# A change to a kernel

A Trainium2 kernel in raw Bass. Each change is traced through the code before it is run; then its result is given, and at the end why.

## The inputs

From the reference program:

~~~python
kernel_name = 'mk_adaln_ffn_d1_seqx_r4_5651e8'
_drawn_inputs = setup_inputs
def setup_inputs(seed: int=0):
    np.random.seed(seed)
    _w = jnp.asarray
    def _rec_inputs():
        import jax
        import jax.numpy as jnp
        _rk = jax.random.key(seed)
        x = 7.22e-05 + 1 * jax.random.normal(jax.random.fold_in(_rk, 1), (8, 512, 256), jnp.float32)
        _lenS = 512 - jax.random.randint(jax.random.fold_in(_rk, 7), (8,), 0, max(1, 512 // 4) + 1, jnp.int32)
        _lenS2 = 512 - jax.random.randint(jax.random.fold_in(_rk, 8), (8,), 0, max(1, 512 // 4) + 1, jnp.int32)
        cond_2048 = 0.997298 + 0.498944 * jax.random.normal(jax.random.fold_in(_rk, 11), (8, 512), jnp.float32)
        return (x, cond_2048)
    x, cond_2048 = _rec_inputs()
    def _L0_cond_setup():
        import jax, jax.numpy as jnp
        import numpy as np
        EPS_IN = 1e-05
        EPS_DM = 1e-08
        def _dcoef(weight, style):
            return jax.lax.rsqrt(jnp.einsum('oi,bi->bo', jnp.square(weight), jnp.square(style)) + EPS_DM)
        key = jax.random.key(seed)
        ks = jax.random.split(key, 7)
        B, S, H = (8, 256, 256)
        lim = 1.0 / np.sqrt(H)
        u = lambda k, shp: jax.random.uniform(k, shp, jnp.float32, -lim, lim)
        return {'x': jax.random.normal(ks[0], (B, S, H), jnp.float32), 'q_weight': u(ks[1], (H, H)), 'k_weight': u(ks[2], (H, H)), 'v_weight': u(ks[3], (H, H)), 'w_weight': u(ks[4], (H, H)), 'u_weight': u(ks[5], (H, H)), 'styles': jax.random.normal(ks[6], (B, 2 * H), jnp.float32) * 0.5 + 1.0, 'num_heads': 16}
    _L0_cond_all = _L0_cond_setup()
    _L0_cond_in = {k: v for k, v in _L0_cond_all.items() if k in ('q_weight', 'k_weight', 'v_weight', 'w_weight', 'u_weight')}
    del _L0_cond_all
    def _L0_ffn_setup():
        import jax, jax.numpy as jnp
        import numpy as np
        INT8_MAX = 127.0
        def _absmax_scale(x, axes):
            amax = jnp.max(jnp.abs(x), axis=axes, keepdims=True)
            return jnp.maximum(amax, 1e-12) / INT8_MAX
        key = jax.random.key(seed)
        k1, k2 = jax.random.split(key)
        lhs = jax.random.normal(k1, (4, 2048, 256), dtype=jnp.float32)
        rhs = jax.random.normal(k2, (256, 256), dtype=jnp.float32)
        return {'lhs': lhs, 'rhs': rhs}
    _L0_ffn_all = _L0_ffn_setup()
    _L0_ffn_in = {k: v for k, v in _L0_ffn_all.items() if k in ('rhs',)}
    del _L0_ffn_all
    return {'x': x, 'cond_2048': cond_2048, 'L0_cond_q_weight': _L0_cond_in['q_weight'], 'L0_cond_k_weight': _L0_cond_in['k_weight'], 'L0_cond_v_weight': _L0_cond_in['v_weight'], 'L0_cond_w_weight': _L0_cond_in['w_weight'], 'L0_cond_u_weight': _L0_cond_in['u_weight'], 'L0_ffn_rhs': _L0_ffn_in['rhs']}
def setup_inputs(seed=0):
    import zlib
    import numpy as np
    out = dict(_drawn_inputs(seed))
    spreads = {}
    factors = {}
    for name, (base, spread) in spreads.items():
        noise = np.random.default_rng([zlib.crc32(name.encode()), seed]).standard_normal(out[name].shape)
        drawn = base * np.exp(spread * noise) if base else spread * noise
        out[name] = jnp.asarray(drawn.astype(out[name].dtype))
    for name, factor in factors.items():
        out[name] = (out[name] * factor).astype(out[name].dtype)
    return out
~~~

## The kernel

This version passes the check below. Parts that the changes do not touch are left out, as marked.

~~~python
from contextlib import ExitStack
import concourse.bass as bass
from concourse import mybir
F32 = mybir.dt.float32
F32R = mybir.dt.float32r
BF16 = mybir.dt.bfloat16
I32 = mybir.dt.int32
ALU = mybir.AluOpType
ACT = mybir.ActivationFunctionType
AX = mybir.AxisListType
P = 128
INT8_MAX = 127.0
MAGIC = 1.5 * 2.0 ** 23
EPS_NORM, EPS_DEMOD, EPS_AMAX = 1e-5, 1e-8, 1e-12
SAFE_SCORE = 60.0
Q_PARTS = (0, 0, 1)
K_PARTS = (0, 1, 0)
PART_PRODUCTS = ((0, 0), (0, 1), (1, 0))
WQ, WK, WV, WW, WU = range(5)
class Tally:
    def __init__(self):
        self.count = 0
# ... lines 23 to 32 left out
                [("v", a, 0), ("rhs", 0, 2)]]
    if t == last:
        return [[("v", t, 1), ("v", t, 2)],
                [("v", t, 3), ("yqt", y, 1)],
                [("y", z, 0), ("ffn", y, 0), ("ffn", y, 1)],
                [("y", z, 1)],
                [("yqt", z, 0)],
                [("yqt", z, 1)],
                [("ffn", z, 0), ("ffn", z, 1)],
                [("y", t, 0), ("y", t, 1)]]
    ffn = [[("ffn", y, n)] if y >= 0 else [] for n in range(2)]
    return [[("v", t, 1), ("v", t, 2)],
            [("v", t, 3), ("xt", a, 0), ("xt", a, 1)] + ([("yqt", y, 1)] if y >= 0 else []),
            [("y", z, 0)] + ffn[0],
            [("q", a, 0), ("k", a, 0)],
            [("q", a, 1), ("k", a, 1)],
            [("y", z, 1), ("norms", a, 0)],
            ffn[1] + [("fold", a, 0)],
            [("v", a, 0), ("yqt", z, 0)]]
def adaln_ffn_kernel(nc, x, cond, wq, wk, wv, ww, wu, rhs, out):
    B, S, H = x.shape
    NH, D = 16, H // 16
    KT = S // P
    HC = H // P
    G = NH // 4
    HG = P // D
    NB = len(Q_PARTS)
    BIAS = NB * D
    ROWS = BIAS + 2
    HALF = P // 2
    NP = NH // 2
    GP = NP // HC
    DV = 32
    ROUNDS = G * KT
    UNITS = 2 * ROUNDS
    SUPER = ROUNDS // 2
    RING = 3
    NW = 3
    M_USES = NH * KT + 1
    STACK = 2 * 2 * NB * 16
    SHIFT = 2 * 2 * 16
    ORDER = [("cond", 0, 0), ("sums", 0, 0), ("xt", 0, 0), ("xt", 0, 1), ("sums", 0, 1), ("norms", 0, 0), ("fold", 0, 0),
             ("rows", 0, 0), ("rows", 0, 1)]
    PROLOGUE_USES = len(ORDER)
    for t in range(B):
        for fill in step_fills(t, B - 1):
            ORDER += fill
    USE = {key: n for n, key in enumerate(ORDER)}
    assert len(USE) == len(ORDER)
    zero_dram = nc.dram_tensor("zero_dram", (2, NP, S), F32).ap()
    rows_dram = nc.dram_tensor("rows_dram", (B, 3, H), F32).ap()
    ctx = ExitStack()
    with ctx:
        def sb(name, shape, dt=F32):
            return ctx.enter_context(nc.sbuf_tensor(name, shape, dt))
        def sem(name):
            return ctx.enter_context(nc.semaphore(name))
        ident = sb("ident", [P, P])
        ones = sb("ones", [P, P])
        head_ones = sb("head_ones", [P, 32], BF16)
        half = sb("half", [P, 1])
        wv_nat = sb("wv_nat", [P, HC, H])
        ww_t = sb("ww_t", [P, HC, H])
        wu_t = sb("wu_t", [P, HC, H])
        table = sb("table", [P, 1])
        first_batch = sb("first_batch", [B, P])
        qk_w = sb("qk_w", [P, 2, 2, HC, H], F32R)
        vs_w = sb("vs_w", [P, 2, HC, 2 * H], F32R)
        rhs_q = sb("rhs_q", [P, HC, H], BF16)
        rhs_amax = sb("rhs_amax", [P, HC])
        rhs_scale = sb("rhs_scale", [P, HC])
        rhs_inv = sb("rhs_inv", [P, HC])
        rhs_scale_row = sb("rhs_scale_row", [P, H])
        cond_t = sb("cond_t", [P, 2 * HC, B])
        cond_sq = sb("cond_sq", [P, 2 * HC, B])
        demod = sb("demod", [P, 5 * HC, B])
        demod_sum = sb("demod_sum", [P, 5 * HC, B])
        demod_t = sb("demod_t", [P, 5 * HC, B])
        cols = sb("cols", [P, B, 4])
        x_sb = sb("x_sb", [P, KT, H])
        rows = sb("rows", [P, 4, H])
        stats = sb("stats", [P, KT, 6])
        mv = sb("mv", [P, KT, 2])
        var_eps = sb("var_eps", [P, KT])
        rstd = sb("rstd", [P, KT])
        x_t = sb("x_t", [P, 2, HC, S], F32R)
        parts = sb("parts", [P, 4, 2, S], F32R)
        squares = sb("squares", [P, 4, S], BF16)
        norm_max = sb("norm_max", [P, 1])
# ... lines 122 to 133 left out
        probs = sb("probs", [P, RING, 4, S])
        in_half = sb("in_half", [P, 2])
        o_raw = sb("o_raw", [P, S])
        den = sb("den", [P, S])
        den_t = sb("den_t", [P, S])
        inv_den = sb("inv_den", [P, S // DV, 2])
        inv_t = den_t
        HALF_S = S // 2
        o_n = sb("o_n", [P, 2, S])
        probs_flat = probs[:, :, :, :].rearrange("p r j t -> p (r j t)")
        w_sq = probs_flat[:, 0:5 * HC * H].rearrange("p (m c i) -> p m c i", m=5, c=HC)
        zero_rows = probs_flat[0:2 * NP, 5 * HC * H:5 * HC * H + S]
        cond_nat = probs_flat[0:B, 5 * HC * H + S:5 * HC * H + S + 2 * H]
        y_q = sb("y_q", [P, KT, H])
        x_res = sb("x_res", [P, KT, H])
        res = sb("res", [P, KT, H])
        amax = sb("amax", [P, KT])
        y_scale = sb("y_scale", [P, 2, KT])
        y_inv = sb("y_inv", [P, KT])
        demod_rows = o_n[:, :, :].rearrange("p k h -> p (k h)")[0:B, 0:3 * H].rearrange(
            "b (m o) -> b m o", m=3)
        y_qt = sb("y_qt", [P, HC, S], BF16)
        y_int = sb("y_int", [P, KT, H], BF16)
        ident_b = sb("ident_b", [P, P], BF16)
        by_two = [y_q[:, :, :].rearrange("p (m c) i -> p m c i", m=2),
                  x_res[:, :, :].rearrange("p (m c) i -> p m c i", m=2)]
        w_nat = [by_two[0][:, 0, :, :], by_two[0][:, 1, :, :], wv_nat[:, :, :], by_two[1][:, 0, :, :], by_two[1][:, 1, :, :]]
        rhs_nat = res[:, 0:HC, :]
        rhs_t = skip[:, 1, 0:HC, :]
        rhs_diag = skip[:, 1, HC, :].rearrange("p (c o) -> p c o", c=HC)
        scores = ctx.enter_context(nc.psum_tensor("scores", [P, 4, S], F32))
        o_acc = ctx.enter_context(nc.psum_tensor("o_acc", [P, S], F32))
        work = ctx.enter_context(nc.psum_tensor("work", [P, NW, S], F32))
        def first_bank(m):
            return scores[:, m, :] if m < 4 else o_acc[:, :]
        w_loaded = [sem(f"w_loaded{m}") for m in range(5)]
        rhs_loaded, cond_loaded = sem("rhs_loaded"), sem("cond_loaded")
        first_x = [sem(f"first_x{i}") for i in range(2)]
        rows_stored, rows_loaded, style_loaded = sem("rows_stored"), sem("rows_loaded"), sem("style_loaded")
        x_loaded, res_loaded, pool_stored = sem("x_loaded"), sem("res_loaded"), sem("pool_stored")
        stack_loaded = [sem(f"stack_loaded{g}") for g in range(HC)]
        shift_loaded = sem("shift_loaded")
        zero_loaded = [sem(f"zero_loaded{par}") for par in range(2)]
        pool_setup, const_ready = sem("pool_setup"), sem("const_ready")
        k_cleared = sem("k_cleared")
        q_cleared = [sem(f"q_cleared{par}") for par in range(2)]
        demod_summed, root_ready, demod_ready = sem("demod_summed"), sem("root_ready"), sem("demod_ready")
        weight_ready, w_sq_ready, rhs_ready = sem("weight_ready"), sem("w_sq_ready"), sem("rhs_ready")
        first_rows = sem("first_rows")
        cond_ready, split_hi, split_done = sem("cond_ready"), sem("split_hi"), sem("split_done")
        first_ready, first_hi, wu_ready, ww_ready = sem("first_ready"), sem("first_hi"), sem("wu_ready"), sem("ww_ready")
        cols_ready, demod_rows_ready = sem("cols_ready"), sem("demod_rows_ready")
        work_ready, work_freed = sem("work_ready"), sem("work_freed")
        wvs_ready, wd_ready = sem("wvs_ready"), sem("wd_ready")
        var_ready, rstd_ready, xn_ready, xt_ready = sem("var_ready"), sem("rstd_ready"), sem("xn_ready"), sem("xt_ready")
        hi_ready, low_ready, zero_stored = sem("hi_ready"), sem("low_ready"), sem("zero_stored")
        squares_ready, norms_summed, norms_ready = sem("squares_ready"), sem("norms_summed"), sem("norms_ready")
        flag_ready, fold_ready, v_ready = sem("flag_ready"), sem("fold_ready"), sem("v_ready")
        m_ready, m_freed = sem("m_ready"), sem("m_freed")
        shift_ready, last_stored = sem("shift_ready"), sem("last_stored")
        inverse_ready, demod_step = sem("inverse_ready"), sem("demod_step")
        st_ready, exp_done, pv_done, o_saved = sem("st_ready"), sem("exp_done"), sem("pv_done"), sem("o_saved")
        den_ready = sem("den_ready")
        o_normed, yq_ready, yqt_ready = sem("o_normed"), sem("yq_ready"), sem("yqt_ready")
        last_normed = sem("last_normed")
        res_ready, res_added = sem("res_ready"), sem("res_added")
        last_added, integers_t, product_t = sem("last_added"), sem("integers_t"), sem("product_t")
        dve_step = sem("dve_step")
        unit_ready, half_ready = sem("unit_ready"), sem("half_ready")
        spare = sem("spare")
        block = ctx.enter_context(nc.Block())
        @block.sync
        def _(sp):
            def load_x(a):
                sp.dma_start(x_sb[:, :, :], x[a].rearrange("(k p) h -> p k h", p=P)).then_inc(x_loaded, 16)
                sp.dma_start(rows[:, 0, :], cond[a, 0:H].partition_broadcast(P)).then_inc(style_loaded, 16)
            def load_rows(a):
                sp.dma_start(rows[:, 1:4, :], rows_dram[a].partition_broadcast(P)).then_inc(rows_loaded, 16)
            def load_residual(z):
                sp.dma_start(x_res[:, :, :], x[z].rearrange("(k p) h -> p k h", p=P)).then_inc(res_loaded, 16)
            def wait(semaphore, value):
                sp.wait_ge(semaphore, value)
                sp.sem_inc(spare, 1)
            def zero_shift(par):
                for e in range(2):
                    sp.dma_start(q_stack[e * HALF + BIAS:e * HALF + ROWS, par, :, :].bitcast(F32), zero_dram[:, :, :]
                                 ).then_inc(zero_loaded[par], 16)
            def load_stack(a, n, part):
                g, is_k = n // 2, n % 2
                stack, which = (k_stack, K_PARTS) if is_k else (q_stack, Q_PARTS)
                wait((hi_ready, low_ready)[part], a * 4 + (n + 1))
                for j in range(NB):
                    if which[j] == part:
                        for e in range(2):
                            rows_of = slice(e * HALF + j * D, e * HALF + (j + 1) * D)
                            sp.dma_start(stack[rows_of, a % 2, g * GP:(g + 1) * GP, :].bitcast(F32),
                                         parts[e * HALF:(e + 1) * HALF, n, part, :].bitcast(F32)
                                         ).then_inc(stack_loaded[g], 16)
            def load_shift(a):
                wait(flag_ready, a + 1)
                small = sp.value_load(flag[0:1, 0:1], min_val=0, max_val=1)
                with sp.If(small == 1):
                    sp.sem_inc(shift_loaded, SHIFT)
                with sp.Else():
                    if a >= 2:
                        wait(zero_loaded[a % 2], a // 2 * 32)
                    wait(shift_ready, a + 1)
                    for j in range(2):
                        for e in range(2):
                            row = e * HALF + BIAS + j
                            sp.dma_start(q_stack[row:row + 1, a % 2, :, :].bitcast(F32),
                                         shift[e * NP:(e + 1) * NP, j, :].bitcast(F32)).then_inc(shift_loaded, 16)
                sp.nop()
            first = x[0].rearrange("(k p) h -> p k h", p=P)
            sp.dma_start(x_sb[:, 0:2, :], first[:, 0:2, :]).then_inc(first_x[0], 16)
            sp.dma_start(rows[:, 0, :], cond[0, 0:H].partition_broadcast(P)).then_inc(style_loaded, 16)
            sp.dma_start(x_sb[:, 2:4, :], first[:, 2:4, :]).then_inc(first_x[1], 16)
            sp.wait_ge(w_loaded[WK], 16)
            sp.wait_ge(first_x[0], 16)
            for m, w in ((WV, wv), (WW, ww), (WU, wu)):
                sp.dma_start(w_nat[m], w.rearrange("(c p) i -> p c i", p=P)).then_inc(w_loaded[m], 16)
            sp.dma_start(rhs_nat, rhs.rearrange("(c p) o -> p c o", p=P)).then_inc(rhs_loaded, 16)
            sp.wait_ge(xt_ready, 2)
            load_x(1)
            sp.wait_ge(q_cleared[0], 1)
            load_stack(0, 0, 0)
            load_stack(0, 0, 1)
            sp.wait_ge(k_cleared, 1)
            load_stack(0, 1, 1)
            load_stack(0, 2, 0)
            load_stack(0, 2, 1)
            load_stack(0, 3, 1)
            load_shift(0)
            sp.wait_ge(demod_rows_ready, 1)
            sp.dma_start(rows_dram[:, :, :], demod_rows[:, :, :]).then_inc(rows_stored, 16)
            sp.wait_ge(q_cleared[1], 1)
            sp.wait_ge(k_cleared, 2)
            sp.wait_ge(zero_stored, 16)
            for t in range(B):
                a, y = t + 1, t - 2
                if 2 <= a < B:
                    wait(exp_done, t * UNITS)
                    zero_shift(a % 2)
                if y >= 0:
                    wait(res_added, 2 * y)
                    load_residual(y)
                if a < B:
                    if t == 0:
                        wait(rows_stored, 16)
                    wait(v_ready, a * KT)
                    wait(wd_ready, a)
                    load_rows(a)
                    if a + 1 < B:
                        wait(work_ready, USE[("xt", a, 1)] + 1)
                        load_x(a + 1)
                    for n in range(4):
                        for part in range(2):
                            load_stack(a, n, part)
                    load_shift(a)
            for z in (B - 2, B - 1):
                wait(res_added, 2 * z)
                load_residual(z)
            for i in range(2):
                if i == 0:
                    sp.wait_ge(res_added, 2 * (B - 1) + 1)
                else:
                    sp.wait_ge(last_added, 1)
                sp.dma_start(out[B - 1, 2 * i * P:2 * (i + 1) * P, :].rearrange("(k p) h -> p k h", p=P),
                             res[:, 2 * i:2 * i + 2, :]).then_inc(last_stored, 16)
            sp.wait_ge(last_stored, 32)
            sp.wait_ge(pool_stored, 16 * (B - 1))
        @block.gpsimd
        def _(pool):
            nc.gpsimd.memset(ident[:, :], 0.0).then_inc(pool_setup, 1)
            pool.wait_ge(pool_setup, 1)
            nc.gpsimd.affine_select(out=ident[:, :], in_=ident[:, :], compare_op=ALU.not_equal, fill=1.0, base=0,
                                    pattern=[[-1, P]], channel_multiplier=1).then_inc(const_ready, 1)
            nc.gpsimd.memset(half[:, :], -0.5).then_inc(pool_setup, 1)
            nc.gpsimd.memset(ones[:, :], 1.0).then_inc(const_ready, 1)
            nc.gpsimd.memset(zero_rows, 0.0).then_inc(pool_setup, 1)
            pool.wait_ge(const_ready, 1)
            nc.gpsimd.tensor_copy(ident_b[:, :], ident[:, :]).then_inc(unit_ready, 1)
            nc.gpsimd.memset(first_batch[:, :], 0.0).then_inc(pool_setup, 1)
            pool.wait_ge(pool_setup, 4)
            nc.gpsimd.memset(first_batch[0:1, :], 1.0).then_inc(pool_setup, 1)
            nc.gpsimd.memset(k_stack[:, 0, :, :].bitcast(F32), 1.0).then_inc(k_cleared, 1)
            pool.wait_ge(pool_setup, 5)
            nc.gpsimd.dma_start(zero_dram.rearrange("j h t -> (j h) t"), zero_rows).then_inc(zero_stored, 16)
            nc.gpsimd.memset(v_aug[:, :, :, :], 1.0).then_inc(pool_setup, 1)
            pool.wait_ge(pool_setup, 6)
            def inverse_root(a):
                pool.wait_ge(var_ready, a + 1)
                nc.gpsimd.tensor_tensor(rstd[:, :], var_eps[:, :], half[:, :].broadcast_to([P, KT]), ALU.pow
                                        ).then_inc(rstd_ready, 1)
            def demodulation():
                some = slice(2 * HC, 5 * HC)
                root, square = demod[:, some, :], demod_t[:, some, :]
# ... lines 331 to 345 left out
            def scale_values(a):
                for c in range(HC):
                    last = nc.gpsimd.tensor_scalar(wv_scaled[:, c, :], wv_nat[:, c, :], cols[:, a, 2 + c:3 + c],
                                                   None, ALU.mult)
                last.then_inc(wvs_ready, 1)
            def demodulate_output(b):
                if b == 0:
                    pool.wait_ge(first_rows, 1)
                else:
                    pool.wait_ge(rows_loaded, b * 16)
                for c in range(HC):
                    last = nc.gpsimd.tensor_tensor(w_demod[:, b % 2, c, :], ww_t[:, c, :], rows[:, 2, :], ALU.mult)
                last.then_inc(wd_ready, 1)
            def square(a, n):
                pool.wait_ge(hi_ready, a * 4 + (n + 1))
                nc.gpsimd.tensor_tensor(squares[:, n, :], parts[:, n, 0, :], parts[:, n, 0, :], ALU.mult
                                        ).then_inc(squares_ready, 1)
            def add_residual(z):
                pool.wait_ge(res_loaded, z * 16 + 16)
                for i in range(1 if z == B - 1 else 2):
                    two = slice(2 * i, 2 * i + 2)
                    pool.wait_ge(res_ready, z * 2 + (i + 1))
                    nc.gpsimd.tensor_tensor(res[:, two, :], res[:, two, :], x_res[:, two, :], ALU.add
                                            ).then_inc(res_added, 1)
            def store(z):
                pool.wait_ge(res_added, z * 2 + 2)
                pool.sem_inc(spare, 1)
                nc.gpsimd.dma_start(out[z].rearrange("(k p) h -> p k h", p=P), res[:, :, :]).then_inc(pool_stored, 16)
# ... lines 374 to 403 left out
        def _(act):
            act.dma_start(cond_nat, cond[:, :]).then_inc(cond_loaded, 16)
            for m, w in ((WQ, wq), (WK, wk)):
                act.dma_start(w_nat[m], w.rearrange("(c p) i -> p c i", p=P)).then_inc(w_loaded[m], 16)
            act.wait_ge(const_ready, 2)
            nc.scalar.activation(table[:, :], ones[:, 0:1], ACT.Sqrt)
            def squared(m):
                act.wait_ge(weight_ready, m + 1)
                nc.scalar.activation(w_sq[:, m, :, :], first_bank(m).rearrange("p (c o) -> p c o", c=HC), ACT.Square
                                     ).then_inc(w_sq_ready, 1)
            def rounded(m, dst, done):
                nc.scalar.activation(dst, first_bank(m).rearrange("p (c o) -> p c o", c=HC), ACT.Copy).then_inc(done, 1)
            def roots(chunks, done):
                act.wait_ge(demod_summed, done)
                nc.scalar.activation(demod[:, chunks, :], demod_sum[:, chunks, :], ACT.Sqrt).then_inc(root_ready, 1)
            def first_features(c):
                use = USE[("xt", 0, c)]
                act.wait_ge(work_ready, use + 1)
                nc.scalar.activation(x_t[:, 0, c, :], work[:, use % NW, :], ACT.Copy).then_inc(first_hi, 1)
            squared(WQ)
            squared(WK)
            rounded(WQ, qk_w[:, 0, WQ, :, :], split_hi)
            rounded(WK, qk_w[:, 0, WK, :, :], split_hi)
            roots(slice(0, 2 * HC), 1)
            squared(WV)
            squared(WW)
            squared(WU)
            rounded(WV, vs_w[:, 0, :, 0:H], split_hi)
            first_features(0)
            first_features(1)
            rounded(WU, wu_t[:, :, :], wu_ready)
            rounded(WW, ww_t[:, :, :], ww_ready)
            def high_part(a, n):
                if a == 0:
                    bank = scores[:, n, :]
                    act.wait_ge(first_ready, n + 1)
                    if n == 0:
                        act.wait_ge(cols_ready, 1)
                else:
                    use = USE[("k" if n % 2 else "q", a, n // 2)]
                    bank = work[:, use % NW, :]
                    act.wait_ge(work_ready, use + 1)
                    act.wait_ge(stack_loaded[n // 2], a * STACK)
                scale = cols[:, a, n // 2:n // 2 + 1] if n % 2 == 0 else 1.0
                nc.scalar.activation(parts[:, n, 0, :], bank, ACT.Copy, scale=scale).then_inc(hi_ready, 1)
            def load_first_keys(n, j):
                for e in range(2):
                    rows_of = slice(e * HALF + j * D, e * HALF + (j + 1) * D)
                    act.dma_start(k_stack[rows_of, 0, n // 2 * GP:(n // 2 + 1) * GP, :].bitcast(F32),
                                  parts[e * HALF:(e + 1) * HALF, n, 0, :].bitcast(F32)).then_inc(stack_loaded[n // 2], 16)
            def exponentials(r):
                for u in (2 * r, 2 * r + 1):
                    act.wait_ge(st_ready, u + 1)
                    if u % 2 == 0 and r >= RING:
                        act.wait_ge(pv_done, r - RING + 1)
                    pair = 2 * (u % 2)
                    nc.scalar.activation(probs[:, r % RING, pair:pair + 2, :], scores[:, pair:pair + 2, :],
                                         ACT.Exp).then_inc(exp_done, 1)
            def save_first(pair):
                act.wait_ge(pv_done, KT * (2 * pair + 1))
                if pair > 0:
                    act.wait_ge(o_normed, pair)
                nc.scalar.activation(o_raw[:, :], o_acc[:, :], ACT.Copy, scale=in_half[:, 0:1])
                nc.scalar.activation(den[:, :], o_acc[:, :], ACT.Copy, scale=in_half[:, 1:2]).then_inc(o_saved, 1)
            high_part(0, 0)
            high_part(0, 1)
            act.wait_ge(hi_ready, 2)
            act.wait_ge(k_cleared, 1)
            act.sem_inc(spare, 1)
            load_first_keys(1, 0)
            roots(slice(2 * HC, 5 * HC), 2)
            load_first_keys(1, 2)
            high_part(0, 2)
            high_part(0, 3)
            act.wait_ge(hi_ready, 4)
            act.sem_inc(spare, 1)
            load_first_keys(3, 0)
            load_first_keys(3, 2)
            nc.scalar.activation(table[:, :], ones[:, 0:1], ACT.Exp)
            use = USE[("fold", 0, 0)]
            act.wait_ge(work_ready, use + 1)
            nc.scalar.activation(vs_w[:, 0, :, H:2 * H], work[:, use % NW, :].rearrange("p (c o) -> p c o", c=HC), ACT.Copy
                                 ).then_inc(first_hi, 1)
            act.wait_ge(zero_stored, 16)
            act.wait_ge(half_ready, 1)
            act.sem_inc(spare, 1)
            for t in range(B):
                a = t + 1
                for i in range(SUPER):
                    exponentials(t * ROUNDS + 2 * i)
                    if i in (2, 6):
                        save_first(2 * t + i // 4)
                    exponentials(t * ROUNDS + 2 * i + 1)
                    if a < B:
                        if i == 3:
# ... lines 499 to 503 left out
            for i in range(2):
                act.wait_ge(integers_t, i + 1)
                nc.scalar.activation(y_qt[:, :, 2 * i * P:2 * (i + 1) * P],
                                     scores[:, 2 + i, :].rearrange("p (c t) -> p c t", c=HC), ACT.Copy, bias=-MAGIC
                                     ).then_inc(yqt_ready, 1)
        @block.vector
        def _(dve):
            chain, taken = Tally(), Tally()
            def link(instruction):
                instruction.then_inc(dve_step, 1)
                chain.count += 1
                dve.wait_ge(dve_step, chain.count)
            def ready(*key):
                use = USE[key]
                assert use == taken.count, key
                taken.count += 1
                dve.wait_ge(work_ready, use + 1)
                return work[:, use % NW, :]
            def split(hi, lo, value):
                link(nc.vector.tensor_copy(hi, value))
                link(nc.vector.tensor_tensor(lo, value, hi, ALU.subtract))
            def modulate(a):
                dve.wait_ge(x_loaded, a * 16)
                dve.wait_ge(style_loaded, a * 16 + 16)
                link(nc.vector.tensor_tensor(x_sb[:, :, :], x_sb[:, :, :],
                                             rows[:, 0, :].unsqueeze(1).broadcast_to([P, KT, H]), ALU.mult))
            def measure():
                for k in range(KT):
                    last = nc.vector.bn_stats(stats[:, k, :], x_sb[:, k, :])
                link(last)
                dve.sem_inc(spare, 1)
                for k in range(KT):
                    last = nc.vector.bn_aggr(mv[:, k, :], stats[:, k, :])
                link(last)
                nc.vector.tensor_scalar(var_eps[:, :], mv[:, :, 1], EPS_NORM, None, ALU.add).then_inc(var_ready, 1)
            def normalise_x(a):
                dve.wait_ge(rstd_ready, a + 1)
                for k in range(KT):
                    last = nc.vector.tensor_scalar(x_sb[:, k, :], x_sb[:, k, :], mv[:, k, 0:1], rstd[:, k:k + 1],
                                                   ALU.subtract, ALU.mult)
                last.then_inc(xn_ready, 1)
            def features(a, c):
                split(x_t[:, 0, c, :], x_t[:, 1, c, :], ready("xt", a, c))
                dve.sem_inc(work_freed, 1)
                dve.sem_inc(xt_ready, 1)
            def low_part(a, n):
# ... lines 550 to 552 left out
                if n % 2:
                    nc.vector.tensor_tensor(parts[:, n, 1, :], bank, parts[:, n, 0, :], ALU.subtract
                                            ).then_inc(low_ready, 1)
                else:
                    nc.vector.scalar_tensor_tensor(parts[:, n, 1, :], bank, cols[:, a, g:g + 1],
                                                   parts[:, n, 0, :], ALU.mult, ALU.subtract
                                                   ).then_inc(low_ready, 1)
                if a > 0:
                    dve.wait_ge(low_ready, a * 4 + (n + 1))
                    dve.sem_inc(work_freed, 1)
            def skip_matrix(a):
                bank = ready("fold", a, 0).rearrange("p (c o) -> p c o", c=HC)
                split(vs_w[:, 0, :, H:2 * H], vs_w[:, 1, :, H:2 * H], bank)
                dve.sem_inc(work_freed, 1)
                dve.sem_inc(fold_ready, 1)
# ... lines 568 to 581 left out
            def largest_norms(a):
                dve.wait_ge(norms_summed, a + 1)
                nc.vector.reduce_max(norm_max[:, :], work[:, USE[("norms", a, 0)] % NW, :], AX.X
                                     ).then_inc(norms_ready, 1)
# ... lines 586 to 618 left out
            def add_second(pair):
                dve.wait_ge(pv_done, KT * (2 * pair + 2))
                dve.wait_ge(o_saved, 2 * pair + 1)
                nc.vector.scalar_tensor_tensor(den[:, :], o_acc[:, :], in_half[:, 0:1], den[:, :], ALU.mult, ALU.add
                                               ).then_inc(den_ready, 1)
                nc.vector.scalar_tensor_tensor(o_raw[:, :], o_acc[:, :], in_half[:, 1:2], o_raw[:, :], ALU.mult, ALU.add
                                               ).then_inc(o_saved, 1)
            def invert(pair):
                dve.wait_ge(den_ready, pair + 1)
                link(nc.vector.transpose(den_t[:, :], den[:, :]))
                by_half = den_t[:, :].rearrange("p (b e d) -> p b e d", e=2, d=D)
                for e in range(2):
                    last = nc.vector.reciprocal(inv_den[:, :, 1 - e], by_half[:, :, e, 0])
                link(last)
                link(nc.vector.transpose(inv_t[:, :].rearrange("p (b e d) -> p b e d", e=2, d=D),
                                         inv_den[:, :, :].unsqueeze(3).broadcast_to([P, S // DV, 2, D])))
            def normalise(pair):
                if pair == 0:
                    dve.wait_ge(rows_stored, 16)
                dve.wait_ge(o_saved, 2 * pair + 2)
                if pair < 2 * B - 1:
                    nc.vector.tensor_tensor(o_n[:, pair % 2, :], o_raw[:, :], inv_t[:, :], ALU.mult).then_inc(o_normed, 1)
                else:
                    for i in range(2):
                        tokens = slice(i * HALF_S, (i + 1) * HALF_S)
                        nc.vector.tensor_tensor(o_n[:, pair % 2, tokens], o_raw[:, tokens], inv_t[:, tokens], ALU.mult
                                                ).then_inc(last_normed, 1)
            def add_skip(z, i):
                two = slice(2 * i, 2 * i + 2)
                if z == B - 1:
                    dve.wait_ge(product_t, i + 1)
                    bank = work[:, USE[("y", z, i)] % NW, :]
                else:
                    bank = ready("y", z, i)
                link(nc.vector.tensor_tensor(y_q[:, two, :], bank.rearrange("p (k o) -> p k o", k=2),
                                             skip[:, z % 2, two, :], ALU.add))
                if z < B - 1:
                    dve.sem_inc(work_freed, 1)
# ... lines 657 to 676 left out
            def integers(z, i):
                link(nc.vector.tensor_scalar(y_qt[:, :, 2 * i * P:2 * (i + 1) * P],
                                             ready("yqt", z, i).rearrange("p (c t) -> p c t", c=HC), -INT8_MAX, None,
                                             ALU.max))
                dve.sem_inc(yqt_ready, 1)
                dve.sem_inc(work_freed, 1)
# ... lines 683 to 713 left out
            def right_integers():
                nc.vector.tensor_scalar(rhs_q[:, :, :], ready("rhs", 0, 1).rearrange("p (c o) -> p c o", c=HC), MAGIC,
                                        None, ALU.subtract).then_inc(work_freed, 1)
            def right_scales():
                nc.vector.tensor_copy(rhs_scale_row[:, :], ready("rhs", 0, 2)[:, 0:H]).then_inc(work_freed, 1)
# ... lines 719 to 731 left out
            nc.vector.tensor_tensor(cond_sq[:, :, :], cond_t[:, :, :], cond_t[:, :, :], ALU.mult).then_inc(cond_ready, 1)
            def rest(m, hi, lo, done):
                dve.wait_ge(split_hi, done)
                nc.vector.tensor_tensor(lo, first_bank(m).rearrange("p (c o) -> p c o", c=HC), hi, ALU.subtract
                                        ).then_inc(split_done, 1)
            def sums(i, chunks):
                n = chunks.stop - chunks.start
                link(nc.vector.tensor_scalar(demod_sum[:, chunks, :],
                                             ready("sums", 0, i)[:, 0:n * B].rearrange("p (c b) -> p c b", b=B),
                                             EPS_DEMOD, None, ALU.add))
                dve.sem_inc(work_freed, 1)
                dve.sem_inc(demod_summed, 1)
# ... lines 744 to 783 left out
            with nc.allow_low_precision("only for the bound of the scores"):
                for n in (2, 3):
                    dve.wait_ge(hi_ready, n + 1)
                    nc.vector.tensor_tensor(squares[:, n, :], parts[:, n, 0, :], parts[:, n, 0, :], ALU.mult
                                            ).then_inc(squares_ready, 1)
            low_part(0, 2)
# ... lines 790 to 811 left out
            for t in range(B):
# ... lines 813 to 825 left out
                if t == B - 1:
# ... lines 827 to 839 left out
                    product(z, 1)
                    taken.count += 2
                    break
                features(a, 0)
# ... lines 844 to 866 left out
                if z >= 0:
                    add_skip(z, 1)
                else:
                    right_integers()
                bound_flag(a)
                normalise(2 * t)
                if z >= 0:
                    quantise(z, 1)
                if y >= 0:
                    product(y, 1)
                skip_matrix(a)
                v_and_skip(a, 0)
                row_shift(a)
                if t == 0:
                    right_scales()
                if z >= 0:
                    integers(z, 0)
            add_second(2 * B - 1)
            invert(2 * B - 1)
            normalise(2 * B - 1)
            for i in range(2):
                add_skip(B - 1, i)
                quantise(B - 1, i)
            product(B - 1, 0)
            product(B - 1, 1)
            dve.wait_ge(res_loaded, 16 * B)
            nc.vector.tensor_tensor(res[:, 2:4, :], res[:, 2:4, :], x_res[:, 2:4, :], ALU.add).then_inc(last_added, 1)
        @block.tensor
        def _(pe):
            def transpose(dst, src, rows=P):
                return nc.tensor.transpose(dst, src, ident[0:rows, 0:rows])
            def claim(*key):
                use = USE[key]
                if use >= NW:
                    pe.wait_ge(work_freed, use - NW + 1)
                return work[:, use % NW, :]
            def scores_of(r):
                t, g, kt = r // ROUNDS, r % ROUNDS // KT, r % KT
                if r % ROUNDS == 0 and t >= 2:
                    pe.wait_ge(zero_loaded[t % 2], t // 2 * 32)
                if r % (ROUNDS // HC) == 0:
                    pe.wait_ge(stack_loaded[r % ROUNDS // (ROUNDS // HC)], t * STACK + STACK)
                for u in (2 * r, 2 * r + 1):
                    if u >= 2:
                        pe.wait_ge(exp_done, u - 1)
                    head = 4 * (g // 2) + 2 * (u % 2) + g % 2
                    for e in range(2):
                        top = e * HALF
                        last = nc.tensor.matmul(scores[:, 2 * (u % 2) + e, :],
                                                k_stack[top:top + ROWS, t % 2, head, kt * P:(kt + 1) * P],
                                                q_stack[top:top + ROWS, t % 2, head, :], start=True, stop=True)
                    last.then_inc(st_ready, 1)
            def values_of(r):
                t, g, kt = r // ROUNDS, r % ROUNDS // KT, r % KT
                if g == 0:
                    pe.wait_ge(v_ready, t * KT + kt + 1)
                if kt == 0 and r > 0:
                    pe.wait_ge(o_saved, r // KT)
                pe.wait_ge(exp_done, 2 * r + 2)
                for j in range(4):
                    last = nc.tensor.matmul(o_acc[DV * j:DV * (j + 1), :], v_aug[:, kt, 4 * g + j, :],
                                            probs[:, r % RING, 2 * (j % 2) + j // 2, :], start=(kt == 0), stop=(kt == KT - 1))
                last.then_inc(pv_done, 1)
            def x_transposed(a, c):
                if c == 0:
                    pe.wait_ge(xn_ready, a + 1)
                bank = claim("xt", a, c)
                for k in range(KT):
                    last = transpose(bank[:, k * P:(k + 1) * P], x_sb[:, k, c * P:(c + 1) * P])
                last.then_inc(work_ready, 1)
            def projected(kind, a, g):
                if kind == "q" and g == 0:
                    pe.wait_ge(xt_ready, a * 2 + 2)
                m = WQ if kind == "q" else WK
                if a == 0:
                    pe.wait_ge(split_done, m + 1)
                    if g == 1:
                        pe.wait_ge(split_done, 3)
                        pe.wait_ge(ww_ready, 1)
                    bank, done = scores[:, 2 * g + m, :], first_ready
                else:
                    bank, done = claim(kind, a, g), work_ready
                operands = [(qk_w[:, i, m, c, g * P:(g + 1) * P], x_t[:, j, c, :])
                            for c in range(HC) for i, j in PART_PRODUCTS]
                for n, (lhs, right) in enumerate(operands):
                    last = nc.tensor.matmul(bank, lhs, right, start=(n == 0), stop=(n == len(operands) - 1))
                last.then_inc(done, 1)
            def skip_matrix(a):
                pe.wait_ge(wvs_ready, a + 1)
                if a == 0:
                    pe.wait_ge(wu_ready, 1)
                bank = claim("fold", a, 0)
                for hc in range(HC):
                    for c in range(HC):
                        last = nc.tensor.matmul(bank[:, hc * H:(hc + 1) * H], wv_scaled[:, c, hc * P:(hc + 1) * P],
                                                wu_t[:, c, :], start=(c == 0), stop=(c == HC - 1))
                last.then_inc(work_ready, 1)
            def values(b, k):
                if k == 0:
                    pe.wait_ge(fold_ready, b + 1)
                bank = claim("v", b, k)
                operands = [(x_t[:, i, c, k * P:(k + 1) * P], vs_w[:, j, c, :])
                            for c in range(HC) for i, j in PART_PRODUCTS]
                for n, (lhs, right) in enumerate(operands):
                    last = nc.tensor.matmul(bank, lhs, right, start=(n == 0), stop=(n == len(operands) - 1))
                last.then_inc(work_ready, 1)
            def norms(a):
                pe.wait_ge(squares_ready, a * 4 + 4)
                bank = claim("norms", a, 0)
                for n in range(4):
                    last = nc.tensor.matmul(bank[32 * n:32 * (n + 1), :], head_ones[:, :], squares[:, n, :],
                                            start=True, stop=True)
                last.then_inc(norms_summed, 1)
            def norms_transposed(a):
                pe.wait_ge(norms_ready, a + 1)
                bank = work[:, USE[("norms", a, 0)] % NW, :]
                transpose(bank[0:1, 0:P], norm_max[:, :]).then_inc(work_ready, 1)
            def row_maxima(a, uses_done):
                pe.wait_ge(flag_ready, a + 1)
                pe.sem_inc(spare, 1)
                small = pe.value_load(flag[0:1, 0:1], min_val=0, max_val=1)
                with pe.If(small == 1):
                    pe.sem_inc(m_ready, M_USES)
                with pe.Else():
                    pe.wait_ge(work_freed, uses_done)
                    for g in range(HC):
                        pe.wait_ge(stack_loaded[g], a * STACK + STACK)
                    for k in range(KT):
                        for h in range(NH):
                            n = k * NH + h
                            if n >= NW:
                                pe.wait_ge(m_freed, a * M_USES + (n - NW + 1))
                            rows_of = slice(h // NP * HALF, h // NP * HALF + BIAS)
                            nc.tensor.matmul(work[:, n % NW, :], q_stack[rows_of, a % 2, h % NP, k * P:(k + 1) * P],
                                             k_stack[rows_of, a % 2, h % NP, :], start=True, stop=True
                                             ).then_inc(m_ready, 1)
                    pe.wait_ge(m_freed, a * M_USES + (M_USES - 1))
                    for k in range(KT):
                        last = transpose(work[0:NH, 0, k * P:(k + 1) * P], row_max[:, k, :])
                    last.then_inc(m_ready, 1)
                    pe.wait_ge(m_freed, a * M_USES + M_USES)
                    pe.wait_ge(shift_loaded, a * SHIFT + SHIFT)
                pe.nop()
            def transpose_pair(bank, src, i, done):
                for c in range(HC):
                    for k in range(2):
                        last = transpose(bank[:, (2 * c + k) * P:(2 * c + k + 1) * P],
                                         src[:, 2 * i + k, c * P:(c + 1) * P])
                last.then_inc(done, 1)
            def output(z, i):
                pe.wait_ge(o_normed, 2 * z + 2)
                if i == 0:
                    pe.wait_ge(wd_ready, z + 1)
                bank = claim("y", z, i)
                for k in range(2):
                    tok = slice((2 * i + k) * P, (2 * i + k + 1) * P)
                    for c in range(HC):
                        last = nc.tensor.matmul(bank[:, k * H:(k + 1) * H], o_n[:, c, tok], w_demod[:, z % 2, c, :],
                                                start=(c == 0), stop=(c == HC - 1))
                last.then_inc(work_ready, 1)
            def last_output(z, i, c):
                if c == 0:
                    pe.wait_ge(o_normed, 2 * z + 1)
                    pe.wait_ge(wd_ready, z + 1)
                    bank = claim("y", z, i)
                else:
                    pe.wait_ge(last_normed, i + 1)
                    bank = work[:, USE[("y", z, i)] % NW, :]
# ... lines 1035 to 1052 left out
            def int_product(z, i):
                pe.wait_ge(yqt_ready, z * 2 + (i + 1))
                if z == B - 1:
                    bank, done = scores[:, i, :], product_t
                else:
                    bank, done = claim("ffn", z, i), work_ready
                for k in range(2):
                    tok = slice((2 * i + k) * P, (2 * i + k + 1) * P)
                    for c in range(HC):
                        last = nc.tensor.matmul(bank[:, k * H:(k + 1) * H], y_qt[:, c, tok], rhs_q[:, c, :],
                                                start=(c == 0), stop=(c == HC - 1))
                last.then_inc(done, 1)
            def right_features():
                pe.wait_ge(rhs_loaded, 16)
                bank = claim("rhs", 0, 0)
                for kc in range(HC):
                    for c in range(HC):
                        last = transpose(bank[:, c * H + kc * P:c * H + (kc + 1) * P],
                                         rhs_nat[:, kc, c * P:(c + 1) * P])
                last.then_inc(work_ready, 1)
            def right_integers():
                pe.wait_ge(rhs_ready, 1)
                bank = claim("rhs", 0, 1)
                for c in range(HC):
                    for kc in range(HC):
                        last = transpose(bank[:, kc * H + c * P:kc * H + (c + 1) * P],
                                         rhs_t[:, c, kc * P:(kc + 1) * P])
                last.then_inc(work_ready, 1)
            def right_scales():
                bank = claim("rhs", 0, 2)
                for c in range(HC):
                    last = nc.tensor.matmul(bank[:, c * P:(c + 1) * P], ones[:, :], rhs_diag[:, c, :],
                                            start=True, stop=True)
                last.then_inc(work_ready, 1)
# ... lines 1087 to 1151 left out
            def rows_of_first():
                pe.wait_ge(demod_rows_ready, 1)
                bank = claim("row", 0, 0)
                nc.tensor.matmul(bank[:, :], first_batch[:, :], demod_rows[:, 0:2, :].rearrange("b m o -> b (m o)"),
                                 start=True, stop=True).then_inc(work_ready, 1)
                bank = claim("row", 0, 1)
                nc.tensor.matmul(bank[:, 0:H], first_batch[:, :], demod_rows[:, 2, :],
                                 start=True, stop=True).then_inc(work_ready, 1)
            def keep_clock(bank, n):
                for _ in range(n):
                    nc.tensor.matmul(bank[:, 0:P], ones[:, :], ident[:, :], start=True, stop=True)
# ... lines 1163 to 1170 left out
            def transposed(m):
                pe.wait_ge(w_loaded[m], 16)
                for oc in range(HC):
                    for c in range(HC):
                        dst = first_bank(m)[:, c * H + oc * P:c * H + (oc + 1) * P]
                        if m in (WQ, WK):
                            dst = dst.rearrange("p (e d r) -> p e r d", e=2, d=D)
                        last = transpose(dst, w_nat[m][:, oc, c * P:(c + 1) * P])
                last.then_inc(weight_ready, 1)
            def summed(bank, m, at):
                pe.wait_ge(w_sq_ready, m + 1)
                style = 0 if m <= WV else HC
                for g in range(HC):
                    for c in range(HC):
                        last = nc.tensor.matmul(bank[:, (at * HC + g) * B:(at * HC + g + 1) * B],
                                                w_sq[:, m, c, g * P:(g + 1) * P], cond_sq[:, style + c, :],
                                                start=(c == 0), stop=(c == HC - 1))
                return last
# ... lines 1189 to 1221 left out
            for t in range(B):
                for i in range(SUPER):
                    r = t * ROUNDS + 2 * i
                    scores_of(r)
                    if r > 0:
# ... lines 1227 to 1231 left out
                    fill(t, i)
            values_of(B * ROUNDS - 2)
            values_of(B * ROUNDS - 1)
            def keep_busy(n):
                for _ in range(n):
                    nc.tensor.matmul(o_acc[:, 0:P], ones[:, :], ident[:, :], start=True, stop=True)
# ... lines 1238 to 1247 left out
_INS = ['x', 'cond_2048', 'L0_cond_q_weight', 'L0_cond_k_weight', 'L0_cond_v_weight', 'L0_cond_w_weight',
        'L0_cond_u_weight', 'L0_ffn_rhs']
def kernel(**inputs):
# ... lines 1251 to 1256 left out
    for name in _INS:
        a = _np.ascontiguousarray(inputs[name])
        arrays[f"in_{name}_dram"] = a
        args.append(nc.dram_tensor(f"in_{name}_dram", a.shape, _mybir.dt.from_np(a.dtype), kind="ExternalInput").ap())
    shape = inputs['x'].shape
    o = nc.dram_tensor("out_0_dram", shape, _mybir.dt.float32, kind="ExternalOutput").ap()
# ... lines 1263 to 1266 left out
~~~

## The check

Each version is built for the chip and then run in the instruction-level simulator with its race detector on. The run must end, and the outputs must be finite and agree with the reference within bounds. A version can fail by a data race, a semaphore race, a deadlock, NaN or inf, wrong values, a read of memory that it has not written, or a refusal by the build. The simulator fills memory that was never written with NaN and refuses most reads of bytes that still belong to an earlier tile.

## Change 1, to the kernel above

~~~diff
--- before.py
+++ after.py
@@ -71,6 +71,7 @@
     M_USES = NH * KT + 1
     STACK = 2 * 2 * NB * 16
     SHIFT = 2 * 2 * 16
+    UNDER_WAY = 4
     ORDER = [("cond", 0, 0), ("sums", 0, 0), ("xt", 0, 0), ("xt", 0, 1), ("sums", 0, 1), ("norms", 0, 0), ("fold", 0, 0),
              ("rows", 0, 0), ("rows", 0, 1)]
     PROLOGUE_USES = len(ORDER)
@@ -218,6 +219,12 @@
                 for e in range(2):
                     sp.dma_start(q_stack[e * HALF + BIAS:e * HALF + ROWS, par, :, :].bitcast(F32), zero_dram[:, :, :]
                                  ).then_inc(zero_loaded[par], 16)
+            issued = Tally()
+            def room_for_stack(a):
+                ahead = issued.count - UNDER_WAY
+                issued.count += 1
+                if ahead >= 0:
+                    wait(stack_loaded[ahead // (2 * 2 * NB)], a * STACK + (ahead % (2 * 2 * NB) + 1) * 16)
             def load_stack(a, n, part):
                 g, is_k = n // 2, n % 2
                 stack, which = (k_stack, K_PARTS) if is_k else (q_stack, Q_PARTS)
@@ -225,6 +232,8 @@
                 for j in range(NB):
                     if which[j] == part:
                         for e in range(2):
+                            if a > 0:
+                                room_for_stack(a)
                             rows_of = slice(e * HALF + j * D, e * HALF + (j + 1) * D)
                             sp.dma_start(stack[rows_of, a % 2, g * GP:(g + 1) * GP, :].bitcast(F32),
                                          parts[e * HALF:(e + 1) * HALF, n, part, :].bitcast(F32)
@@ -286,6 +295,7 @@
                     if a + 1 < B:
                         wait(work_ready, USE[("xt", a, 1)] + 1)
                         load_x(a + 1)
+                    issued.count = 0
                     for n in range(4):
                         for part in range(2):
                             load_stack(a, n, part)
~~~

### Trace

1. The diff, hunk by hunk.
   - Hunk 1 adds the Python constant `UNDER_WAY = 4`, which touches no memory.
   - Hunk 2 adds the `issued` tally and `room_for_stack(a)`, a wait on SP against `stack_loaded[0]` or `stack_loaded[1]`.
   - Hunk 3 calls it before each stack DMA when `a > 0`.
   - Hunk 4 sets `issued.count = 0` once per batch before the `load_stack` loop.
   - No buffer, bank, shape or access pattern changes.

2. Names. `Tally` has `count = 0` at creation. `issued` is defined inside the SP body before `load_stack` runs. `issued.count` is an attribute assignment, so no scoping problem arises. `wait` is defined above it and adds a `sem_inc(spare, 1)`. Nothing here stops the build.

3. Do the counts match? `NB` = 3, so `STACK` = 2·2·3·16 = 192 and the divisor `2 * 2 * NB` is 12. For one `n`, three `j` times two `e` make six DMAs. Group `g` covers `n = 2g, 2g+1`, hence 12 DMAs and 192 increments. Per batch there are 24 DMAs, counts 0 to 23. DMAs 0–11 raise `stack_loaded[0]`, 12–23 raise `stack_loaded[1]`, and `ahead // 12` selects the same split. The arithmetic is consistent.

4. Does the base `a * STACK` hold?
   - For batch 0, group 0 gets 4 + 2 + 2 from SP (`load_stack(0, 0, 0)`, `(0, 0, 1)`, `(0, 1, 1)`) and 4 from ACT's `load_first_keys`, 12 in all. Group 1 is alike.
   - For `a = 1`, SP first waits `hi_ready >= 5`, and `high_part(1, 0)` issues that increment after `act.wait_ge(stack_loaded[n // 2], a * STACK)`, that is 192. Group 1 is covered the same way through `high_part(1, 2)`.
   - All earlier batches have therefore landed when a new batch's first increment arrives. The older increments are closed off by that ACT wait.

5. First trips, `a = 1`.
   - `load_stack(1, 0, 0)`: `Q_PARTS = (0, 0, 1)`, so `j` = 0, 1 and `e` = 0, 1 give counts 0–3, with `ahead` from −4 to −1 and no wait. Four DMAs are issued back to back, each `.then_inc(stack_loaded[g], 16)` on `stack_loaded[0]`.
   - `load_stack(1, 0, 1)` waits `low_ready >= 5`, which says nothing about those DMAs.
   - Count 4 then gives `ahead = 0`: a wait for `stack_loaded[0] >= 208`.

6. Which increments can meet 208? Four DMAs may be in flight, able to bring the value from 192 up to 256. The Trainium skill, on why a DMA increments its semaphore by 16, says that the engines of a DMA finish independently and that two DMAs in flight sharing one semaphore let a threshold pass before the earlier one has landed. It also says completion is not FIFO per issuing engine. So 208 can be met by DMA 0 alone, by DMA 2 alone, or by partial counts from several. Issue order on SP gives no fixed provider of this wait.

7. Middle and last trips. Count 11 has `ahead = 7`, a wait for 192 + 128 = 320 while DMAs 7–10 may still be outstanding, all on the same semaphore. Count 16 moves to `stack_loaded[1]` with `ahead = 12`, for 208, with DMAs 12–15 in flight. Count 23 has `ahead = 19`, for 320. Count 15 has `ahead = 11`, for 384, the full group total, which is determinate. The other thresholds are intermediate sums.

8. Do older waits show the same pattern? `scores_of` and `row_maxima` wait `a * STACK + STACK`, the full total. `zero_loaded` is awaited at multiples of 32 after two DMAs, `shift_loaded` at a full `SHIFT`, `last_stored` at 32. Each takes every increment issued to that point. The added intermediate thresholds are new in kind.

9. Can data be harmed? Nothing reads a stack on the strength of the new wait, and consumers still need the full total, so values are not endangered. The fault would lie in the semaphore itself.

10. Can it hang? Each new wait needs only DMAs SP has already issued: at `ahead = k`, DMAs 0 to k+3 are issued, and their sum reaches the threshold. `load_shift` and the next batch come later but are not needed for it. No cycle appears.

11. Some lines are left out (`low_part` partly, `fill`, `row_shift`). They do not bear on which increments reach `stack_loaded` on SP.

12. Forecast: the build should succeed and the values would be right, but the wait of step 5 at `a = 1` can be met by different increments of DMAs in flight together. It is present on every schedule as an unordered relation, so the race detector is expected to report a semaphore race there first.

Verdict before the run: it fails with a semaphore race (chance of passing: 10 in 100).

### Result

The version failed with a semaphore race.

~~~text
SemaphoreRace: SP (I-142) waits for semaphore $115 stack_loaded0 >= 208, which can be met by SP (I-135) (incremented it to 208) and also by SP (I-138) (incremented it to 256): on hardware the wait may pass after either.
~~~

## Trying a fix

Step 6 found this fault. The first added wait, `stack_loaded0 >= 208`, lets four unordered DMAs provide its 16; SP I-135 reaches 208 and SP I-138 reaches 256. Step 7's partial sums share the slip. Here each added wait is to count every increment already issued on its semaphore.

~~~diff
--- before.py
+++ after.py
@@ -222,8 +222,9 @@
             issued = Tally()
             def room_for_stack(a):
-                ahead = issued.count - UNDER_WAY
+                before = issued.count
                 issued.count += 1
-                if ahead >= 0:
-                    wait(stack_loaded[ahead // (2 * 2 * NB)], a * STACK + (ahead % (2 * 2 * NB) + 1) * 16)
+                if before > 0 and before % UNDER_WAY == 0:
+                    group = (before - 1) // (2 * 2 * NB)
+                    wait(stack_loaded[group], a * STACK + (before - group * 2 * 2 * NB) * 16)
             def load_stack(a, n, part):
                 g, is_k = n // 2, n % 2
~~~

Before DMAs 4, 8 and 12, SP waits for 64, 128 and 192 above the base on `stack_loaded[0]`; before 16 and 20, for 64 and 128 on `stack_loaded[1]`. Each is the full sum issued there, and later increments follow the wait. Twelve divides by four, so no set straddles groups. The base rests on ACT's waits seen through `hi_ready`. No wait needs an unissued DMA. The left-out lines leave a small risk. Chance of passing: 92 in 100.

The patched version passed the check.

The run confirms that waits for whole totals are accepted; the patched version was not run on a chip. The patch cures the fault with more order than needed: four DMAs must all land before the next is issued, so the sliding overlap goes. When `small == 1`, no printed wait before count 0 covers the previous batch's last four DMAs, so the bound of four can still be exceeded there. In the other branch `row_maxima` waits for both groups of that batch.

## Why change 1 failed

A wait that different increments can meet is a race. The rule comes from the message and from the Trainium skill on DMAs that share a semaphore. Before the change, no printed wait on `stack_loaded` was for an intermediate count: readers awaited `a * STACK + STACK`, every increment issued for that group.

On a chip the old wait could pass without DMA 0 landed. Yet the printed code lets nothing read on it; it only throttles SP. So likely only the checker objects (not run on a chip).

The trace in hindsight. Step 6 decided the case, and it holds; steps 3, 4 and 5 give the counts it rests on. Step 4's sentence that all earlier batches have landed at a new batch's first increment is true only for each semaphore by itself: the first increment on `stack_loaded[0]` can come while the previous batch's DMAs on `stack_loaded[1]` are still in flight. Step 9's view that data is safe and step 10's that nothing hangs follow from the printed waits; the run of the patched version agrees with both for its own waits. Step 11 set aside left-out lines, and the message names only SP instructions. No second fault showed.

To carry over. When a change throttles DMAs by waiting for an intermediate count on a semaphore that several DMAs in flight share, check which increments can reach that count. An increment that the wait does not count is safe when it is ordered after the wait, or after the increments that the wait counts; if it is ordered after neither, the wait races.
